# A change to a kernel

A Trainium2 kernel in raw Bass. Each change is traced through the code before it is run; then its result is given, and at the end why.

## The inputs

From the reference program:

~~~python
kernel_name = 'mk_xattn_seq_d1_seqx_r4_954da3'
~~~

The reference program's inputs, by name, type and shape:

~~~text
x: float32 [16, 112, 1024]
ctx_4096: float32 [16, 375, 1024]
L0_xattn_Wq: float32 [1024, 1024]
L0_xattn_Aq: float32 [1024, 16]
L0_xattn_Bq: float32 [16, 1024]
L0_xattn_Wk: float32 [1024, 256]
L0_xattn_Ak: float32 [1024, 16]
L0_xattn_Bk: float32 [16, 256]
L0_xattn_Wv: float32 [1024, 256]
L0_xattn_Av: float32 [1024, 16]
L0_xattn_Bv: float32 [16, 256]
L0_xattn_Wo: float32 [1024, 1024]
L0_xattn_Ao: float32 [1024, 16]
L0_xattn_Bo: float32 [16, 1024]
~~~

## The kernel

This version passes the check below. Parts that the changes do not touch are left out, as marked.

~~~python
from contextlib import ExitStack
import concourse.bass as bass
from concourse import mybir
ALU = mybir.AluOpType
ACT = mybir.ActivationFunctionType
AX = mybir.AxisListType
F32 = mybir.dt.float32
F32R = mybir.dt.float32r
B, NQ, H = 16, 112, 1024
NT = 375
NH, NKV, HD = 32, 8, 32
R = 16
LORA = 32.0 / 16.0
P = 128
KC = H // P
HALVES = 2
JH = NKV // HALVES
RH = NH // NKV
QH = RH * NQ
KVW = NKV * HD
TC = 3
TR = NT // TC
NTE = NT + 1
QG = 4
GROUPS = B // QG
SM = 1.0 / float(HD) ** 0.5
ROWS = B * NQ
OT = ROWS // P
BANK = 512
WBLK = H
assert TR * TC == NT and QH <= BANK and OT * P == ROWS and GROUPS * QG == B
STK = 3 * HD
NS = TC * JH
NN = JH * RH
STM = STK + 1
NAT = 0
STB = 2
TURN = 3
VA, VB = 4, 5
CTX = 6
DEN = 7
S_IN_DEN = (3, 5, 7, 9, 11)
# ... lines 43 to 48 stand in the diff
    + [("I", 0, 0.35), ("J", 0, 0.45)]
    + [("N", i, 0.03 + 0.052 * i) for i in range(JH * RH)] + [("M", 0, 0.90)]
    + [("E0", j, 0.62 + 0.08 * j) for j in range(JH)] + [("E1", j, 0.03 + 0.06 * j) for j in range(JH)],
    key=lambda item: item[2])
COST = {"S": QH, "P": 4 * QH, "D": 4 * QH, "N": NTE, "M": 2 * NQ, "V": 3 * KVW, "T": 2 * NT, "K": 3 * NTE,
        "W": 2 * BANK, "O": 6 * BANK}
LAG = 2
OLAG = 4
def half_order(h, has):
    dense = []
    if h == 0:
        for k in range(KC):
            dense += [("V", t, k) for t in range(TC) if "V" in has]
            dense += [("T", k - LAG, 0)] if "T" in has and k >= LAG else []
    if h == 1:
        for k in range(KC):
            dense += [("K", 0, k)] if "K" in has else []
            dense += [("T", KC - LAG + k // 2, 0)] if "T" in has and k % 2 == 0 and k // 2 < LAG else []
        dense += [("K", 1, k) for k in range(KC) if "K" in has]
    for name, first in (("W0", 0), ("W1", 4), ("W2", 8)):
        if name in has:
            for n in range(first, first + 4):
                dense += [("W", n, 0)] if n < KC else []
                dense += [("O", n - OLAG, 0)] if OLAG <= n < KC + OLAG else []
    need = {"S": "A", "P": "A", "D": "D", "A": "D", "I": "G", "J": "G", "N": "N", "M": "N", "E0": "K", "E1": "E1"}
    plan = [item for item in PLAN if need[item[0]] in has]
    order, at = [], 0
# ... lines 76 to 87 left out
def at_least(eng, sem, n):
    if not isinstance(n, int) or n > 0:
        eng.wait_ge(sem, n)
def xattn_kernel(nc, x, ctxt, Wq, Aq, Bq, Wk, Ak, Bk, Wv, Av, Bv, Wo, Ao, Bo, out):
    stack = ExitStack()
    with stack:
# ... lines 94 to 101 left out
        def place(name, shape, dt, at):
            n = 4
            for s in shape[1:]:
                n *= s
            return nc.alloc_sbuf_tensor_at(name, shape, dt, offset=at), at + (n + 31) // 32 * 32
        r_small = region(512 + 128 + 128 + 2 * NQ * 4 + 512)
        r_ab = region(2 * 4 * H)
        r_w = region(2 * KC * H * 4)
        r_kv = region(4 * KC * KVW * 4)
        r_ct = region(2 * KC * QG * NQ * 4)
        r_cin = region(TC * H * 4)
        r_ks = region(2 * NKV * NTE * 4)
        r_v = region(2 * TC * KVW * 4)
        r_x = region(QG * H * 4 + 2 * QG * QH * 4)
        at = r_small
        ident, at = place("ident", [P, P], F32, at)
        ones, at = place("ones", [TR, HD], F32, at)
        maxima, at = place("maxima", [NQ, HALVES, JH * RH], F32, at)
        neg_max, at = place("neg_max", [JH * RH, HALVES, NQ], F32R, at)
        a_in, at = place("a_in", [P, KC, R], F32, at)
        a_dup, at = place("a_dup", [P, KC, 4, 32], F32, r_ab)
        b_in, at = place("b_in", [P, H], F32, at)
        wq_hi, at = place("wq_hi", [P, KC, H], F32R, r_w)
        wq_lo, at = place("wq_lo", [P, KC, H], F32R, at)
        at = r_w
        qst = [None, None]
        for par in range(2):
            qst[par], at = place(f"q_stack{par}", [P, NKV, QH], F32R, at)
        probs, at = place("probs", [TR, TC, JH, QH], F32, at)
        prob_sum, at = place("prob_sum", [TR, JH, QH], F32, at)
        den_sb, at = place("denominators", [P, QH], F32, at)
        den_rows, at = place("den_rows", [NH, NQ], F32, at)
        inv_rows, at = place("inv_rows", [NH, NQ], F32, at)
# ... lines 135 to 137 left out
        assert at <= r_kv
        wk_hi, at = place("wk_hi", [P, KC, KVW], F32R, r_kv)
        wk_lo, at = place("wk_lo", [P, KC, KVW], F32R, at)
        wv_hi, at = place("wv_hi", [P, KC, KVW], F32R, at)
        wv_lo, at = place("wv_lo", [P, KC, KVW], F32R, at)
        xt_hi, at = place("xt_hi", [P, KC, QG * NQ], F32R, r_ct)
        xt_lo, at = place("xt_lo", [P, KC, QG * NQ], F32R, at)
        ct_hi, at = place("ct_hi", [P, KC, NTE], F32R, r_ct)
        ct_lo, at = place("ct_lo", [P, KC, NTE], F32R, r_ct + KC * QG * NQ * 4)
        ctx_in, at = place("ctx_in", [TR, TC, H], F32, r_cin)
        wo_hi, at = place("wo_hi", [P, KC, H], F32R, r_kv)
        wo_lo, at = place("wo_lo", [P, KC, H], F32R, r_ct)
        assert at <= r_ks
        kst, v_sb = [None, None], [None, None]
        at = r_ks
        for par in range(2):
            kst[par], at = place(f"k_stack{par}", [P, NKV, NTE], F32R, at)
        at = r_v
        for par in range(2):
            v_sb[par], at = place(f"v{par}", [TR, TC, KVW], F32, at)
        x_in, at = place("x_in", [NQ, QG, H], F32, r_x)
        qev_hi, at = place("q_out_hi", [P, QG, RH, NQ], F32R, at)
        qev_lo, at = place("q_out_lo", [P, QG, RH, NQ], F32R, at)
        def staging(tag, at):
# ... lines 162 to 167 left out
            b_st, at = place(f"b_stack{tag}", [P, H], F32R, at)
            return raw, wsum, a_st, b_st, at
        raw1, wsum1, ast1, bst1, at = staging("_qkv", r_ks)
        assert at <= r_x
# ... lines 172 to 184 stand in the diff
        den_scr = nc.dram_tensor("den_scratch", [NH, ROWS], F32, kind="Internal").ap()
        inv_scr = nc.dram_tensor("inv_scratch", [NH, ROWS], F32, kind="Internal").ap()
        def sem(name):
            return stack.enter_context(nc.semaphore(name))
# ... lines 189 to 198 left out
        b_hi = sem("b_hi")
        b_lo = sem("b_lo")
        folded = sem("folded")
# ... lines 202 to 208 stand in the diff
        q_done = sem("q_done")
        q_hi_set = sem("q_hi_set")
        q_lo_set = sem("q_lo_set")
        q_stored = sem("q_stored")
        ctx_loaded = sem("ctx_loaded")
        ct_turned = sem("ct_turned")
# ... lines 215 to 227 left out
        st_done = sem("st_done")
# ... lines 229 to 232 left out
        den_copied = sem("den_copied")
        den_stored = sem("den_stored")
        den_in = sem("den_in")
        inv_set = sem("inv_set")
        inv_stored = sem("inv_stored")
        attn_set = sem("attn_set")
# ... lines 239 to 246 left out
        o_added = sem("o_added")
# ... lines 248 to 251 left out
        def ct_bank(b, k):
            return NAT + k % 2 if isinstance(b, int) and b == 0 else TURN
        def q_bank(g, c):
            first = isinstance(g, int) and g == 0 and c in (2, 3)
            return CTX + c % 2 if first else DENSE + c % 2
        def natural(w):
            return w.rearrange("(k p) n -> k p n", p=P)
        W_ALL = [
            (Wq, Aq, Bq, H), (Wk, Ak, Bk, KVW), (Wv, Av, Bv, KVW), (Wo, Ao, Bo, H),
# ... lines 261 to 264 left out
        AB_LOADS = [16 * 5, 16 * 10, 16 * 15, 16 * (15 + NKV + 4)]
# ... lines 266 to 278 left out
        def w_block(w, n):
            if w == 0:
                return wq_hi[:, n, :], wq_lo[:, n, :]
            if w == W_O:
                return wo_hi[:, n, :], wo_lo[:, n, :]
            hi, lo = (wk_hi, wk_lo) if w == 1 else (wv_hi, wv_lo)
# ... lines 285 to 291 stand in the diff
            with eng.Fori(0, (B - 4) // 2) as pair:
                step(pair, 1, full)
                step(pair, 2, full)
            step(B // 2 - 2, 1, (full[0], full[1] - {"C"}))
            step(B // 2 - 1, 0, ({"A", "D", "V", "N", "E1"}, {"A", "D", "G", "N", "W0"}))
            step(B // 2 - 1, 1, ({"A", "D", "W1"}, {"A", "D", "G", "W2"}))
        def store_den(eng, n, b, h):
            eng.wait_ge(den_copied, n + 1)
            eng.dma_start(den_scr[h * NN:(h + 1) * NN, bass.ds(b * NQ, NQ)].rearrange("(j r) q -> j r q", j=JH),
                          den_sb[0:P:HD, :].rearrange("j (r q) -> j r q", r=RH)).then_inc(den_stored, 16)
        def load_den(eng, b):
            eng.dma_start(den_rows[:, :], den_scr[:, bass.ds(b * NQ, NQ)]).then_inc(den_in, 16)
        def store_inv(eng, b):
            eng.wait_ge(inv_set, b + 1)
            eng.dma_start(inv_scr[:, bass.ds(b * NQ, NQ)], inv_rows[:, :]).then_inc(inv_stored, 16)
        @block.sync
        def _(sp):
            def load_ab(w):
# ... lines 310 to 313 left out
                if w == W_O:
                    heads = A.rearrange("(g r d) e -> g d r e", g=NKV, r=RH)
                    for g in range(NKV):
                        half, j = g // JH, g % JH
                        sp.dma_start(a_in[j * HD:(j + 1) * HD, half * RH:(half + 1) * RH, :], heads[g]
# ... lines 319 to 323 left out
            def load_raw(w, n):
# ... lines 325 to 329 left out
                if w == W_O:
                    half, r = n // RH, n % RH
                    for j in range(JH):
                        row = ((half * JH + j) * RH + r) * HD
                        sp.dma_start(raw[g % 2][j * HD:(j + 1) * HD, :], W[row:row + HD, :]).then_inc(raw_in[g % 2], 16)
                elif w == 0:
                    sp.dma_start(raw[g % 2][:, :], W[n * P:(n + 1) * P, :]).then_inc(raw_in[g % 2], 16)
                else:
                    sp.dma_start(raw[g % 2][:, :].rearrange("p (k n) -> p k n", k=4),
# ... lines 339 to 355 stand in the diff
            for n in range(2):
                load_raw(1, n)
            def store_q(g, half):
                sp.wait_ge(q_lo_set, g * 2 * RH + (half + 1) * RH)
                for hl, t in ((0, qev_hi), (1, qev_lo)):
                    sp.dma_start(q_scr[hl, bass.ds(g * QG, QG), half, :, :].rearrange("b p n -> p b n"),
                                 t[:, :, :, :].bitcast(F32).rearrange("p b r q -> p b (r q)")
                                 ).then_inc(q_stored, 16)
            def next_x(g):
                sp.wait_ge(xt_turned, (g + 1) * KC)
                load_x(g + 1)
# ... lines 367 to 372 left out
            load_ctx(0)
# ... lines 374 to 380 left out
            def load_q(pair, off, h):
                b = 2 * pair + off
                for n, hl in enumerate((0, 1, 0)):
# ... lines 384 to 389 stand in the diff
                for h in range(HALVES):
                    load_q(0, off, h)
            def store_attn(b, h):
                sp.wait_ge(attn_set, 2 * b + h + 1)
                sp.dma_start(at_scr[:, h * RH:(h + 1) * RH, bass.ds(b * NQ, NQ)], attn[h][:, :, :]
                             ).then_inc(attn_stored[h], 16)
            def load_inv(t, par):
                heads = inv_scr.rearrange("(h j r) n -> j h r n", h=HALVES, j=JH)
                for j in range(JH):
                    for h in range(HALVES):
                        sp.dma_start(inv[par][j * HD:(j + 1) * HD, h * RH:(h + 1) * RH, :],
                                     heads[j, h, :, bass.ds(t * P, P)].partition_broadcast(HD)
                                     ).then_inc(inv_in[par], 16)
# ... lines 403 to 409 stand in the diff
                else:
                    sp.wait_ge(at_lo_set, t - 1)
                sp.dma_start(at_raw[par][:, :, :], at_scr[:, :, bass.ds(t * P, P)]).then_inc(at_in[par], 16)
                load_inv(t, par)
            def load_residual(pair, par):
                if not isinstance(pair, int) or pair > 0:
                    sp.wait_ge(out_stored[par], 16 * pair)
                sp.dma_start(res[par][:, :], x_rows[bass.ds((2 * pair + par) * P, P), :]).then_inc(res_in[par], 16)
            def store_tile(pair, par):
                t = 2 * pair + par
                sp.wait_ge(o_added, 2 * t + 2)
                sp.dma_start(out_rows[bass.ds(t * P, P), :], res[par][:, :]).then_inc(out_stored[par], 16)
# ... lines 422 to 430 stand in the diff
                        elif kind == "D":
                            store_den(sp, 2 * b + h - 1, b - 1 + h, 1 - h)
                            if "G" in has[h]:
                                load_den(sp, b - 1)
                        elif kind == "J":
                            store_inv(sp, b - 1)
                        elif kind == "K" and i == 1 and k == 0 and "C" in has[h]:
                            sp.wait_ge(ct_turned, (b + 3) * KC)
                            load_ctx(b + 3)
                        elif kind == "M":
                            sp.wait_ge(m_neg, 2 * (b + 1) + h + 1)
                            sp.dma_start(qst[(off + 1) % 2][STK:STM, h * JH:(h + 1) * JH, :].bitcast(F32)
                                         .rearrange("p j (r q) -> p (j r) q", r=RH),
                                         neg_max[:, h, :].bitcast(F32)).then_inc(m_in[h], 16)
                        elif kind == "W" and i + 1 in range(2, KC):
                            load_raw(W_O, i + 1)
                        elif kind == "E" and "Q" in has[h]:
                            sp.wait_ge(st_done, NS * (2 * b + h + 1))
                            load_q(pair, off + 2, h)
            def wo_factors():
# ... lines 451 to 459 stand in the diff
            with sp.Fori(0, OT // 2 - 2) as pair:
                for par in range(2):
                    load_attn(pair + 1, par)
                    store_tile(pair, par)
                    load_residual(pair + 1, par)
            for par in range(2):
                if par == 1:
                    sp.wait_ge(inv_stored, 16 * B)
                load_attn(OT // 2 - 1, par)
                store_tile(OT // 2 - 2, par)
                load_residual(OT // 2 - 1, par)
# ... lines 471 to 475 left out
        def _(pool):
# ... lines 477 to 495 left out
            for par, t in enumerate((ct_hi, ct_lo)):
                pool.memset(t[:, :, NT:NTE].bitcast(F32), 0.0).then_inc(ones_row, 1)
                pool.wait_ge(ones_row, par + 3)
            def step(pair, off, has):
                b = 2 * pair + off
                for h in range(HALVES):
                    n = 2 * b + h
                    for kind, i, k in half_order(h, has[h]):
                        if kind == "S" and i == 2 * JH - 1:
                            at_least(pool, den_done, n)
                            pool.wait_ge(exp_done, NS * n + 2 * JH)
                            pool.tensor_tensor(prob_sum[:, :, :], probs[:, 0, :, :], probs[:, 1, :, :], ALU.add
                                               ).then_inc(psum_added, 1)
                        elif kind == "S" and i == NS - 1:
                            pool.wait_ge(psum_added, 2 * n + 1)
                            pool.wait_ge(exp_done, NS * (n + 1))
                            pool.tensor_tensor(prob_sum[:, :, :], prob_sum[:, :, :], probs[:, 2, :, :], ALU.add
                                               ).then_inc(psum_added, 1)
                        elif kind == "W" and lo_by_pool(QKV_BLOCKS + i):
                            pool_lo(W_O, i)
            run_steps(pool, step, lambda: None)
        @block.tensor
        def _(pe):
# ... lines 519 to 523 left out
            def turn_a(w, bank):
                if w:
                    pe.wait_ge(w_summed, FIRST_BLOCK[w])
                pe.wait_ge(a_placed, w + 1)
                for k in range(KC):
                    mm = pe.transpose(ps[:, bank + k // 4, (k % 4) * P:(k % 4 + 1) * P],
                                      a_dup[:, k, :, :].rearrange("p a r -> p (a r)"), ident[:, :])
                mm.then_inc(a_turned, 1)
            def fold(w, n, bank):
                g = FIRST_BLOCK[w] + n
                width = W_ALL[w][3]
                a_st, b_st = (ast2, bst2) if w == W_O else (ast1, bst1)
                if n == 0:
                    pe.wait_ge(a_lo, w + 1)
                    pe.wait_ge(b_lo, w + 1)
                else:
                    pe.wait_ge(w_summed, g)
                for m in range(2):
                    if width == H:
                        mm = pe.matmul(ps[:, bank + m, :], a_st[:, n, :], b_st[:, m * BANK:(m + 1) * BANK],
                                       start=True, stop=True)
                    else:
                        for k in range(2):
                            mm = pe.matmul(ps[:, bank + m, k * KVW:(k + 1) * KVW], a_st[:, 4 * n + 2 * m + k, :],
# ... lines 548 to 555 stand in the diff
                                      ident[0:NQ, 0:NQ])
                mm.then_inc(xt_turned, 1)
            def q_piece(g, c, k):
# ... lines 559 to 566 stand in the diff
                        pe.wait_ge(xt_lo_set, g * KC + k + 1)
                    mm = q_piece(g, c, k)
                    if c == 2 * RH - 1:
                        if k == KC - 1:
                            mm.then_inc(q_done, 1)
                        if isinstance(g, int) and g == GROUPS - 1:
# ... lines 573 to 578 stand in the diff
                if k == 0:
                    pe.wait_ge(ctx_loaded, 16 * (b + 1))
                bank = ct_bank(b, k)
                if bank != TURN:
                    at_least(pe, ct_lo_set, k - 1)
                elif k == 0:
                    pe.wait_ge(k_lo_set, NKV * b)
                else:
                    pe.wait_ge(ct_lo_set, b * KC + k)
                for t in range(TC):
                    mm = pe.transpose(ps[:, bank, t * TR:(t + 1) * TR], ctx_in[:, t, k * P:(k + 1) * P],
                                      ident[0:TR, 0:TR])
                mm.then_inc(ct_turned, 1)
            def q_first(k):
                wait_lo(pe, k)
                pe.wait_ge(xt_lo_set, k + 1)
                for c in range(4):
                    mm = q_piece(0, c, k)
                    if k == KC - 1:
                        mm.then_inc(q_done, 1)
            turn_a(0, FOLD)
# ... lines 600 to 618 stand in the diff
                    q_chunk(g, c)
                pe.wait_ge(q_lo_set, g * 2 * RH + 2 * RH - 1)
            for c in range(2 * RH):
                q_chunk(GROUPS - 1, c)
            pe.wait_ge(q_lo_set, GROUPS * 2 * RH)
            wait_qkv(pe)
            pe.wait_ge(ones_row, 4)
            def step(pair, off, has):
                b = 2 * pair + off
                cur, nxt = off % 2, (off + 1) % 2
                for h in range(HALVES):
                    n = 2 * b + h
                    m = 2 * (b + 1) + h
                    for kind, i, k in half_order(h, has[h]):
                        if kind == "V":
                            if k == 0 and i == 0:
                                at_least(pe, k_lo_set, NKV * (b + 1) + JH)
                            dst = ps[0:TR, VA + i // 2, (i % 2) * KVW:(i % 2 + 1) * KVW]
                            rows = slice(i * TR, (i + 1) * TR)
# ... lines 638 to 641 left out
                            mm = pe.matmul(dst, ct_lo[:, k, rows], wv_hi[:, k, :], start=False,
                                           stop=(k == KC - 1), skip_group_check=True)
                            if k == KC - 1 and i >= 1:
                                mm.then_inc(v_done, 1)
                        elif kind == "T":
                            turn_ctx(b + 2, i)
                        elif kind == "K":
                            if k == 0:
                                at_least(pe, v_set, 2 * (b + 1) + 2)
# ... lines 651 to 654 left out
                            cols = slice(i * P, (i + 1) * P)
                            mm = mm3(ps[:, (VA, TURN)[i], 0:NTE], wk_hi[:, k, cols], wk_lo[:, k, cols],
                                     ct_hi[:, k, :], ct_lo[:, k, :], k == 0, k == KC - 1)
                            if k == KC - 1:
                                mm.then_inc(k_done, 1)
                        elif kind == "S":
# ... lines 661 to 667 left out
                            else:
                                pe.wait_ge(exp_done, NS * n + same[-1] + 1)
# ... lines 670 to 672 left out
                            pe.matmul(ps[0:TR, score_bank(i), 0:QH], kst[cur][0:STM, g, c * TR:(c + 1) * TR],
                                      qst[cur][0:STM, g, :], start=True, stop=True).then_inc(st_done, 1)
                        elif kind == "N":
# ... lines 676 to 681 left out
                            mm = pe.matmul(ps[0:NQ, NAT + i % 2, 0:NTE], qst[nxt][0:STK, g, rr * NQ:(rr + 1) * NQ],
                                           kst[nxt][0:STK, g, :], start=True, stop=True)
                            mm.then_inc(nat_done, 1)
# ... lines 685 to 688 left out
                        elif kind == "P":
                            pe.wait_ge(exp_done, NS * n + JH * (i + 1))
# ... lines 691 to 693 left out
                            for j in range(JH):
                                g = h * JH + j
                                mm = pe.matmul(ps[HD * j:HD * (j + 1), CTX, 0:QH],
                                               v_sb[cur][:, i, g * HD:(g + 1) * HD], probs[:, i, j, :],
                                               start=(i == 0), stop=(i == TC - 1))
                            mm.then_inc(pv_done, 1)
                        elif kind == "D":
                            denominators(n - 1)
                        elif kind == "W":
                            if i == 0:
                                pe.wait_ge(v_set, 2 * B)
                            fold(W_O, i, FOLD_O)
                        elif kind == "O":
                            if i == 0:
                                pe.wait_ge(at_lo_set, 1)
                                pe.wait_ge(m_neg, 2 * B)
                            wait_lo(pe, QKV_BLOCKS + i)
                            for m in range(2):
                                o_piece(0, m, i, NAT).then_inc(o_done, 1) if i == KC - 1 else o_piece(0, m, i, NAT)
            def o_piece(par, m, k, bank):
                cols = slice(m * BANK, (m + 1) * BANK)
                return mm3(ps[:, bank + m, :], at_hi[par][:, k, :], at_lo[par][:, k, :],
                           wo_hi[:, k, cols], wo_lo[:, k, cols], k == 0, k == KC - 1)
            def denominators(n):
                pe.wait_ge(psum_added, 2 * n + 2)
                for j in range(JH):
                    mm = pe.matmul(ps[HD * j:HD * (j + 1), DEN, 0:QH], ones[:, :], prob_sum[:, j, :],
                                   start=True, stop=True)
                mm.then_inc(den_done, 1)
            def wo_factors():
                turn_a(W_O, CTX)
            run_steps(pe, step, wo_factors)
            denominators(2 * B - 1)
            def tile(pair, par):
# ... lines 728 to 736 stand in the diff
            with pe.Fori(1, OT // 2) as pair:
                tile(pair, 0)
                tile(pair, 1)
        @block.scalar
        def _(act):
            def ab_hi(w, bank):
# ... lines 743 to 745 left out
                at_least(act, folded, FIRST_BLOCK[w])
                act.activation(b_st[:, 0:width], b_in[:, 0:width], ACT.Copy).then_inc(b_hi, 1)
                act.wait_ge(a_turned, w + 1)
                act.activation(a_st[:, :, :].rearrange("p k n -> p (k n)"),
                               ps[:, bank:bank + 2, :].rearrange("p a n -> p (a n)"), ACT.Copy, scale=LORA
                               ).then_inc(a_hi, 1)
            def block_hi(w, n):
                g = FIRST_BLOCK[w] + n
                act.wait_ge(w_summed, g + 1)
                hi, lo = w_block(w, n)
                act.activation(hi, (wsum2 if w == W_O else wsum1)[g % 2][:, :], ACT.Copy).then_inc(w_hi, 1)
            def x_hi(g, k):
                act.wait_ge(xt_turned, g * KC + k + 1)
                act.activation(xt_hi[:, k, :], ps[:, NAT + k % 2, 0:QG * NQ], ACT.Copy).then_inc(xt_hi_set, 1)
            def q_hi(g, c):
                if c % RH == 0:
                    at_least(act, q_stored, 32 * (2 * g + c // RH))
                act.wait_ge(q_done, g * 2 * RH + c + 1)
                act.activation(qev_hi[:, :, c % RH, :],
                               ps[:, q_bank(g, c), 0:QG * NQ].rearrange("p (b q) -> p b q", b=QG), ACT.Copy
                               ).then_inc(q_hi_set, 1)
            def ctx_hi(b, k):
                act.wait_ge(ct_turned, b * KC + k + 1)
                act.activation(ct_hi[:, k, 0:NT], ps[:, ct_bank(b, k), 0:NT], ACT.Copy).then_inc(ct_hi_set, 1)
            def k_hi(b, par, half, j):
                act.wait_ge(k_done, 2 * b + half + 1)
                at_least(act, st_done, NS * (2 * (b - 2) + half + 1))
                for quad in range(2):
                    op = act.activation(kst[par][HD * quad:HD * (quad + 1), half * JH + j, :],
                                        ps[HD * j:HD * (j + 1), (VA, TURN)[half], 0:NTE], ACT.Copy)
                op.then_inc(k_hi_set, 1)
            ab_hi(0, FOLD)
# ... lines 778 to 797 stand in the diff
                for k in range(KC):
                    x_hi(g + 1, k)
                q_hi(g, 2 * RH - 1)
            for c in range(2 * RH - 1):
                q_hi(GROUPS - 1, c)
            for k in range(KC):
                ctx_hi(0, k)
            q_hi(GROUPS - 1, 2 * RH - 1)
            def step(pair, off, has):
                b = 2 * pair + off
                cur, nxt = off % 2, (off + 1) % 2
                for h in range(HALVES):
                    n = 2 * b + h
                    m = 2 * (b + 1) + h
                    for kind, i, k in half_order(h, has[h]):
# ... lines 813 to 818 left out
                        elif kind == "T":
                            ctx_hi(b + 2, i)
                        elif kind == "E0":
                            k_hi(b + 2, cur, 0, i)
                        elif kind == "E1":
                            k_hi(b + 1, nxt, 1, i)
                        elif kind == "S":
                            c, j = i // JH, i % JH
                            act.wait_ge(st_done, NS * n + i + 1)
                            at_least(act, pv_done, 3 * n + c - 2)
                            at_least(act, psum_added, 2 * n - (1 if c < 2 else 0))
                            act.activation(probs[:, c, j, :], ps[0:TR, score_bank(i), 0:QH], ACT.Exp, scale=SM
                                           ).then_inc(exp_done, 1)
                        elif kind == "D":
                            copy_den(n - 1)
                        elif kind == "M":
                            act.wait_ge(m_turned, m + 1)
                            at_least(act, m_in[h], 16 * (b + 1))
                            act.activation(neg_max[:, h, :], ps[0:JH * RH, NAT, 0:NQ], ACT.Copy, scale=-1.0
# ... lines 838 to 845 stand in the diff
                act.activation(den_sb[:, :], ps[:, DEN, 0:QH], ACT.Copy).then_inc(den_copied, 1)
            def split(pair, par):
                t = 2 * pair + par
                act.wait_ge(at_normal, t + 1)
                at_least(act, o_done, 2 * (t - 1))
                act.activation(at_hi[par][:, :, :], at_raw[par][:, :, :], ACT.Copy).then_inc(at_hi_set, 1)
            def wo_factors():
                act.wait_ge(q_stored, GROUPS * HALVES * 32)
                ab_hi(W_O, CTX)
# ... lines 855 to 861 stand in the diff
            with act.Fori(1, OT // 2) as pair:
                split(pair, 0)
                split(pair, 1)
        @block.vector
        def _(dve):
            dve.memset(a_dup[:, :, :, :].rearrange("p k a r -> p (k a r)"), 0.0).then_inc(a_placed_pad, 1)
            dve.wait_ge(a_placed_pad, 1)
            def ab_place(w):
                dve.wait_ge(ab_in, AB_LOADS[w])
                at_least(dve, a_turned, w)
                for quad in range(4):
                    op = dve.tensor_copy(a_dup[:, :, quad, 0:R], a_in[:, :, :])
                op.then_inc(a_placed, 1)
            def ab_lo(w, bank):
# ... lines 876 to 881 left out
                for quad in (1, 3):
                    rows = slice(32 * quad, 32 * quad + 32)
                    st = a_st[rows, :, :].rearrange("p k n -> p (k n)")
                    op = dve.scalar_tensor_tensor(out=st, in0=ps[rows, bank:bank + 2, :].rearrange("p a n -> p (a n)"),
                                                  scalar=LORA, in1=st, op0=ALU.mult, op1=ALU.subtract)
                op.then_inc(a_lo, 1)
            def block_sum(w, n, bank):
                g = FIRST_BLOCK[w] + n
                raw, wsum = (raw2, wsum2) if w == W_O else (raw1, wsum1)
                dve.wait_ge(folded, g + 1)
                dve.wait_ge(raw_in[g % 2], RAW_LOADS[g])
                if g >= 2:
                    wait_lo(dve, g - 2)
                if w == 0:
                    for m in range(2):
                        cols = slice(m * BANK, (m + 1) * BANK)
                        op = dve.tensor_tensor(
                            wsum[g % 2][:, cols].rearrange("p (r j d) -> p j r d", r=RH, j=JH),
                            ps[:, bank + m, :].rearrange("p (j r d) -> p j r d", j=JH, r=RH),
                            raw[g % 2][:, cols].rearrange("p (j r d) -> p j r d", j=JH, r=RH), ALU.add)
                else:
                    op = dve.tensor_tensor(wsum[g % 2][:, :], ps[:, bank:bank + 2, :].rearrange("p a n -> p (a n)"),
                                           raw[g % 2][:, :], ALU.add)
                op.then_inc(w_summed, 1)
            def block_lo(w, n):
                g = FIRST_BLOCK[w] + n
                if lo_by_pool(g):
                    return
                dve.wait_ge(w_hi, g + 1)
                hi, lo = w_block(w, n)
                dve.tensor_tensor(lo, (wsum2 if w == W_O else wsum1)[g % 2][:, :], hi, ALU.subtract
                                  ).then_inc(w_lo[0], 1)
            def x_lo(g, k):
                dve.wait_ge(xt_hi_set, g * KC + k + 1)
                dve.tensor_tensor(xt_lo[:, k, :], ps[:, NAT + k % 2, 0:QG * NQ], xt_hi[:, k, :], ALU.subtract
                                  ).then_inc(xt_lo_set, 1)
            def q_lo(g, c):
                dve.wait_ge(q_hi_set, g * 2 * RH + c + 1)
                dve.tensor_tensor(qev_lo[:, :, c % RH, :],
                                  ps[:, q_bank(g, c), 0:QG * NQ].rearrange("p (b q) -> p b q", b=QG),
                                  qev_hi[:, :, c % RH, :], ALU.subtract).then_inc(q_lo_set, 1)
# ... lines 923 to 926 left out
            def k_lo(b, par, half, j):
                dve.wait_ge(k_hi_set, NKV * b + half * JH + j + 1)
                dve.tensor_tensor(kst[par][2 * HD:3 * HD, half * JH + j, :],
                                  ps[HD * j:HD * (j + 1), (VA, TURN)[half], 0:NTE],
                                  kst[par][0:HD, half * JH + j, :], ALU.subtract).then_inc(k_lo_set, 1)
            ab_place(0)
            ab_lo(0, FOLD)
            for k in range(KC):
                x_lo(0, k)
                block_sum(0, k, FOLD)
                if k:
# ... lines 938 to 961 stand in the diff
                for k in range(KC):
                    x_lo(g + 1, k)
                q_lo(g, 2 * RH - 1)
            for c in range(2 * RH - 1):
                q_lo(GROUPS - 1, c)
            for k in range(KC):
                ctx_lo(0, k)
            q_lo(GROUPS - 1, 2 * RH - 1)
            ab_place(W_O)
            def invert(b):
                dve.wait_ge(den_in, 16 * (b + 1))
                at_least(dve, inv_stored, 16 * b)
                dve.reciprocal(inv_rows[:, :], den_rows[:, :]).then_inc(inv_set, 1)
            def copy_attn(b, n, h):
                dve.wait_ge(pv_done, TC * (n + 1))
                at_least(dve, attn_stored[h], 16 * b)
                dve.tensor_copy(attn[h][:, :, :].rearrange("p r q -> p (r q)"), ps[:, CTX, 0:QH]
                                ).then_inc(attn_set, 1)
            def step(pair, off, has):
                b = 2 * pair + off
                cur = off % 2
                for h in range(HALVES):
                    n = 2 * b + h
                    m = 2 * (b + 1) + h
                    for kind, i, k in half_order(h, has[h]):
                        if kind == "T":
                            ctx_lo(b + 2, i)
                        elif kind == "E0":
                            k_lo(b + 2, cur, 0, i)
                        elif kind == "E1":
                            k_lo(b + 1, (off + 1) % 2, 1, i)
                        elif kind == "N":
                            dve.wait_ge(nat_done, NN * m + i + 1)
                            dve.tensor_reduce(maxima[:, h, i:i + 1], ps[0:NQ, NAT + i % 2, 0:NT], AX.X,
                                              ALU.max).then_inc(max_done, 1)
                        elif kind == "I":
                            invert(b - 1)
                        elif kind == "A":
                            copy_attn(b - 1 + h, n - 1, 1 - h)
# ... lines 1001 to 1009 stand in the diff
                dve.tensor_tensor(at_raw[par][:, :, :], at_raw[par][:, :, :], inv[par][:, :, :], ALU.mult
                                  ).then_inc(at_normal, 1)
            def split(pair, par):
                dve.wait_ge(at_hi_set, 2 * pair + par + 1)
                dve.tensor_tensor(at_lo[par][:, :, :], at_raw[par][:, :, :], at_hi[par][:, :, :], ALU.subtract
                                  ).then_inc(at_lo_set, 1)
            def add_residual(pair, par):
                t = 2 * pair + par
                dve.wait_ge(res_in[par], 16 * (pair + 1))
# ... lines 1019 to 1032 stand in the diff
                add_residual(0, par)
                split(1, par)
            with dve.Fori(1, OT // 2 - 1) as pair:
                for par in range(2):
                    normalise(pair + 1, par)
                    add_residual(pair, par)
                    split(pair + 1, par)
# ... lines 1040 to 1043 left out
_OUTS = [((B, NQ, H), 'float32')]
# ... lines 1045 to 1061 left out
~~~

## The check

Each version is built for the chip and then run in the instruction-level simulator with its race detector on. The run must end, and the outputs must be finite and agree with the reference within bounds. A version can fail by a data race, a semaphore race, a deadlock, NaN or inf, wrong values, a read of memory that it has not written, or a refusal by the build. The simulator fills memory that was never written with NaN and refuses most reads of bytes that still belong to an earlier tile. The race detector takes semaphore waits and drains, with what follows from them, as order. Queue order serves between TensorE's matmuls and transposes, except in the row-tile case below; on another engine it does not order a compute instruction's write after an earlier compute instruction's read, whatever the distance. It also counts as data races, when nothing orders them, two engines on one PSUM bank and 32-partition quadrant, reads included; two matmuls from different row tiles of one tiling mode into one bank and quadrant; and two Pool instructions in which different Q7 cores both read or both write the same 16 partitions, the cores being counted from each operand's start partition. A wait on an engine's compute instruction covers its earlier compute instructions. Most reads of SBUF or PSUM bytes last written under another tensor's name are refused, padding included.

## Change 1, to the kernel above

~~~diff
--- before.py
+++ after.py
@@ -43,6 +43,7 @@
 FOLD = 2
 FOLD_O = 4
 DENSE = 4
+OUT = (4, 6)
 PLAN = sorted(
     [("S", i, 0.01 + 0.07 * i) for i in range(TC * JH)]
     + [("P", 0, 0.31), ("P", 1, 0.59), ("P", 2, 0.94), ("A", 0, 0.04), ("D", 0, 0.05)]
@@ -172,13 +173,19 @@
         raw2, wsum2, ast2, bst2, at = staging("_o", r_x)
         assert at <= top[0]
         at_raw, at_hi, at_lo, inv, res = ([None, None] for _ in range(5))
-        for par in range(2):
-            at = r_w + par * NKV * QH * 4
-            at_raw[par], at = place(f"attn_rows{par}", [P, KC, P], F32, at)
-            at_hi[par], at = place(f"attn_hi{par}", [P, KC, P], F32R, at)
-            at_lo[par], at = place(f"attn_lo{par}", [P, KC, P], F32R, at)
-            res[par], at = place(f"residual{par}", [P, H], F32, r_ks + par * NKV * NTE * 4)
-            inv[par], at = place(f"inv_tile{par}", [P, KC, P], F32, at)
+        at_raw[0], at = place("attn_rows0", [P, KC, P], F32, r_ab)
+        inv[0], at = place("inv_tile0", [P, KC, P], F32, at)
+        assert at <= r_w
+        at_hi[0], at = place("attn_hi0", [P, KC, P], F32R, max(r_cin, r_ct + KC * H * 4))
+        at_lo[0], at = place("attn_lo0", [P, KC, P], F32R, at)
+        assert at <= r_ks
+        at_raw[1], at = place("attn_rows1", [P, KC, P], F32, r_w)
+        at_hi[1], at = place("attn_hi1", [P, KC, P], F32R, at)
+        at_lo[1], at = place("attn_lo1", [P, KC, P], F32R, at)
+        assert at <= r_w + NKV * QH * 4
+        inv[1], at = place("inv_tile1", [P, KC, P], F32, r_ks)
+        res[1], at = place("residual1", [P, H], F32, at)
+        res[0], at = place("residual0", [P, H], F32, r_ks + NKV * NTE * 4)
         ps = stack.enter_context(nc.psum_tensor("ps", [P, 8, BANK], F32))
         q_scr = nc.dram_tensor("q_scratch", [2, B, HALVES, P, QH], F32, kind="Internal").ap()
         at_scr = nc.dram_tensor("attn_scratch", [P, KC, ROWS], F32, kind="Internal").ap()
@@ -202,7 +209,7 @@
         w_summed = sem("w_summed")
         w_hi = sem("w_hi")
         w_lo = [sem("w_lo_dve"), sem("w_lo_pool")]
-        x_loaded = sem("x_loaded")
+        x_loaded = [sem("x_loaded0"), sem("x_loaded1")]
         xt_turned = sem("xt_turned")
         xt_hi_set = sem("xt_hi_set")
         xt_lo_set = sem("xt_lo_set")
@@ -285,7 +292,7 @@
             return (t[:, 4 * n:4 * n + 4, :].rearrange("p k n -> p (k n)") for t in (hi, lo))
         def run_steps(eng, step, wo_factors):
             full = ({"A", "D", "V", "T", "N", "Q", "E1"}, {"A", "D", "G", "T", "K", "C", "N", "Q"})
-            step(-1, 0, (set(), {"K", "C"}))
+            step(-1, 0, (set(), {"K"}))
             step(-1, 1, ({"V", "T", "N", "E1"}, {"T", "K", "C", "N"}))
             wo_factors()
             step(0, 0, (full[0] - {"D"}, full[1] - {"G"}))
@@ -339,17 +346,22 @@
                                  W[n * 4 * P:(n + 1) * 4 * P, :].rearrange("(k p) n -> p k n", p=P)
                                  ).then_inc(raw_in[g % 2], 16)
             def load_x(g):
-                sp.dma_start(x_in[:, :, :], x[bass.ds(g * QG, QG), :, :].rearrange("b q n -> q b n")
-                             ).then_inc(x_loaded, 16)
+                for half in range(2):
+                    load_x_half(g, half)
+            def load_x_half(g, half):
+                cols = slice(half * H // 2, (half + 1) * H // 2)
+                sp.dma_start(x_in[:, :, cols], x[bass.ds(g * QG, QG), :, cols].rearrange("b q n -> q b n")
+                             ).then_inc(x_loaded[half], 16)
             def load_ctx(b):
                 sp.dma_start(ctx_in[:, :, :],
                              ctxt[bass.ds(b, 1), :, :].rearrange("b (t p) n -> p (b t) n", p=TR)
                              ).then_inc(ctx_loaded, 16)
             sp.wait_ge(zeroed, 1)
             load_ab(0)
+            load_x_half(0, 0)
             load_raw(0, 0)
             load_raw(0, 1)
-            load_x(0)
+            load_x_half(0, 1)
             for n in range(2, KC):
                 load_raw(0, n)
             load_ab(1)
@@ -384,6 +396,8 @@
                     sp.dma_start(qst[off % 2][32 * n:32 * n + HD, h * JH:(h + 1) * JH, :].bitcast(F32),
                                  q_scr[hl, bass.ds(b, 1), h, :, :].rearrange("b (j d) n -> d (b j) n", d=HD)
                                  ).then_inc(q_in[h][off % 2], 16)
+            sp.wait_ge(ct_turned, KC)
+            load_ctx(1)
             sp.wait_ge(q_stored, GROUPS * HALVES * 32)
             sp.wait_ge(q_done, GROUPS * 2 * RH)
             for off in range(2):
@@ -403,7 +417,6 @@
             def load_attn(pair, par):
                 t = 2 * pair + par
                 if isinstance(pair, int) and pair == 0:
-                    sp.wait_ge(st_done, 2 * NS * (B - 1 + par))
                     for h in range(HALVES):
                         sp.wait_ge(attn_stored[h], 16 * 3)
                     sp.wait_ge(inv_stored, 16 * 3)
@@ -422,9 +435,12 @@
             def step(pair, off, has):
                 b = 2 * pair + off
                 for h in range(HALVES):
+                    if "W0" in has[h]:
+                        load_attn(0, 0)
                     if "W1" in has[h]:
-                        load_attn(0, 0)
-                        load_residual(0, 0)
+                        sp.wait_ge(st_done, NS * 2 * (B - 1))
+                        load_attn(0, 1)
+                        load_residual(0, 1)
                     for kind, i, k in half_order(h, has[h]):
                         if kind == "A":
                             store_attn(b - 1 + h, 1 - h)
@@ -451,9 +467,9 @@
                 load_raw(W_O, 0)
                 load_raw(W_O, 1)
             run_steps(sp, step, wo_factors)
-            load_attn(0, 1)
-            load_residual(0, 1)
             store_attn(B - 1, 1)
+            sp.wait_ge(st_done, NS * 2 * B)
+            load_residual(0, 0)
             for h in range(HALVES):
                 sp.wait_ge(attn_stored[h], 16 * B)
             sp.wait_ge(inv_stored, 16 * (B - 1))
@@ -548,8 +564,8 @@
                                            b_st[:, 0:KVW], start=True, stop=True)
                 mm.then_inc(folded, 1)
             def turn_x(g, k):
-                if k == 0:
-                    pe.wait_ge(x_loaded, 16 * g + 16)
+                if k in (0, KC // 2):
+                    pe.wait_ge(x_loaded[k // (KC // 2)], 16 * g + 16)
                 at_least(pe, xt_lo_set, g * KC + k - 1)
                 for b in range(QG):
                     mm = pe.transpose(ps[:, NAT + k % 2, b * NQ:(b + 1) * NQ], x_in[:, b, k * P:(k + 1) * P],
@@ -559,8 +575,10 @@
                 cols = slice(c * P, (c + 1) * P)
                 return mm3(ps[:, q_bank(g, c), 0:QG * NQ], wq_hi[:, k, cols], wq_lo[:, k, cols],
                            xt_hi[:, k, :], xt_lo[:, k, :], k == 0, k == KC - 1)
-            def q_chunk(g, c):
-                if c >= 1:
+            def q_chunk(g, c, after={}):
+                if isinstance(g, int) and g == 0 and c in (4, 5):
+                    pe.wait_ge(q_lo_set, c - 3)
+                elif c >= 1:
                     pe.wait_ge(q_lo_set, g * 2 * RH + c - 1)
                 for k in range(KC):
                     if c == 0:
@@ -573,6 +591,8 @@
                             turn_ctx(0, k)
                         else:
                             turn_x(g + 1, k)
+                    if k in after:
+                        after[k]()
                 if c < 2 * RH - 1:
                     mm.then_inc(q_done, 1)
             def turn_ctx(b, k):
@@ -600,19 +620,16 @@
             for k in range(KC):
                 turn_x(0, k)
                 fold(0, k, FOLD)
-                if k:
-                    q_first(k - 1)
+                if k >= 2:
+                    q_first(k - 2)
+            q_first(KC - 2)
             q_first(KC - 1)
             turn_a(1, FOLD)
             q_chunk(0, 4)
             fold(1, 0, FOLD)
-            q_chunk(0, 5)
-            fold(1, 1, FOLD)
-            turn_a(2, FOLD)
-            q_chunk(0, 6)
-            fold(2, 0, FOLD)
-            q_chunk(0, 7)
-            fold(2, 1, FOLD)
+            q_chunk(0, 5, {4: lambda: fold(1, 1, FOLD)})
+            q_chunk(0, 6, {1: lambda: turn_a(2, FOLD)})
+            q_chunk(0, 7, {0: lambda: fold(2, 0, FOLD), 5: lambda: fold(2, 1, FOLD)})
             pe.wait_ge(q_lo_set, 2 * RH - 1)
             with pe.Fori(1, GROUPS - 1) as g:
                 for c in range(2 * RH):
@@ -728,9 +745,13 @@
                 t = 2 * pair + par
                 pe.wait_ge(at_lo_set, t + 1)
                 for m in range(2):
-                    at_least(pe, o_added, 2 * t + m - 1)
+                    if isinstance(pair, int) and pair == 0:
+                        pe.wait_ge(attn_set, 2 * B)
+                        pe.wait_ge(den_copied, 2 * B)
+                    else:
+                        pe.wait_ge(o_added, 2 * t + m - 3)
                     for k in range(KC):
-                        mm = o_piece(par, m, k, DENSE)
+                        mm = o_piece(par, m, k, OUT[par])
                     mm.then_inc(o_done, 1)
             wait_lo(pe, FIRST_BLOCK[4] - 1)
             tile(0, 1)
@@ -778,20 +799,21 @@
             for k in range(KC):
                 x_hi(0, k)
                 block_hi(0, k)
+            q_hi(0, 0)
+            q_hi(0, 1)
             ab_hi(1, FOLD)
-            for c in range(4):
+            for c in range(2, 5):
                 q_hi(0, c)
-            q_hi(0, 4)
             block_hi(1, 0)
+            block_hi(1, 1)
             q_hi(0, 5)
-            block_hi(1, 1)
             ab_hi(2, FOLD)
             q_hi(0, 6)
-            block_hi(2, 0)
             for k in range(KC):
                 x_hi(1, k)
+                if k in (0, 5):
+                    block_hi(2, k // 5)
             q_hi(0, 7)
-            block_hi(2, 1)
             with act.Fori(1, GROUPS - 1) as g:
                 for c in range(2 * RH - 1):
                     q_hi(g, c)
@@ -838,8 +860,10 @@
                                            ).then_inc(m_neg, 1)
                         elif kind == "W":
                             block_hi(W_O, i)
-                        elif kind == "O" and i == 0:
-                            split(0, 0)
+                            if i == 2:
+                                split(0, 0)
+                        elif kind == "O" and i == 2:
+                            split(0, 1)
             def copy_den(n):
                 act.wait_ge(den_done, n + 1)
                 at_least(act, den_stored, 16 * n)
@@ -855,7 +879,6 @@
             run_steps(act, step, wo_factors)
             copy_den(2 * B - 1)
             store_den(act, 2 * B - 1, B - 1, 1)
-            split(0, 1)
             act.wait_ge(den_stored, 16 * 2 * B)
             load_den(act, B - 1)
             store_inv(act, B - 1)
@@ -938,24 +961,24 @@
                     block_lo(0, k - 1)
             block_lo(0, KC - 1)
             ab_place(1)
+            q_lo(0, 0)
+            q_lo(0, 1)
             ab_lo(1, FOLD)
-            for c in range(5):
+            for c in range(2, 5):
                 q_lo(0, c)
-            block_sum(1, 0, FOLD)
-            block_lo(1, 0)
+            for n in range(2):
+                block_sum(1, n, FOLD)
+                block_lo(1, n)
+            ab_place(2)
             q_lo(0, 5)
-            block_sum(1, 1, FOLD)
-            block_lo(1, 1)
-            ab_place(2)
             ab_lo(2, FOLD)
             q_lo(0, 6)
-            block_sum(2, 0, FOLD)
-            block_lo(2, 0)
             for k in range(KC):
                 x_lo(1, k)
+                if k in (0, 5):
+                    block_sum(2, k // 5, FOLD)
+                    block_lo(2, k // 5)
             q_lo(0, 7)
-            block_sum(2, 1, FOLD)
-            block_lo(2, 1)
             with dve.Fori(1, GROUPS - 1) as g:
                 for c in range(2 * RH - 1):
                     q_lo(g, c)
@@ -1001,9 +1024,12 @@
                         elif kind == "W":
                             block_sum(W_O, i, FOLD_O)
                             block_lo(W_O, i)
-                        elif kind == "O" and i == 0:
-                            normalise(0, 0)
-                            split(0, 0)
+                            if i == 2:
+                                normalise(0, 0)
+                                split(0, 0)
+                        elif kind == "O" and i == 2:
+                            normalise(0, 1)
+                            split(0, 1)
             def normalise(pair, par):
                 dve.wait_ge(at_in[par], 16 * (pair + 1))
                 dve.wait_ge(inv_in[par], 16 * NKV * (pair + 1))
@@ -1019,14 +1045,12 @@
                 for m in range(2):
                     dve.wait_ge(o_done, 2 * t + m + 1)
                     part = res[par][:, m * BANK:(m + 1) * BANK]
-                    bank = NAT if isinstance(pair, int) and t == 0 else DENSE
+                    bank = NAT if isinstance(pair, int) and t == 0 else OUT[par]
                     dve.tensor_tensor(part, ps[:, bank + m, :], part, ALU.add).then_inc(o_added, 1)
             def wo_factors():
                 ab_lo(W_O, CTX)
             run_steps(dve, step, wo_factors)
             copy_attn(B - 1, 2 * B - 1, 1)
-            normalise(0, 1)
-            split(0, 1)
             invert(B - 1)
             for par in range(2):
                 normalise(1, par)
~~~

### Trace

1. The diff in order.
- `OUT = (4, 6)`: output bank pairs.
- SBUF places for `at_raw`, `at_hi`, `at_lo`, `inv` and `res` move.
- `x_loaded` becomes two semaphores.
- `run_steps`: "C" leaves `step(-1, 0, ...)`.
- SP: `load_x` splits by columns; `load_ctx(1)` moves ahead of the q_stored waits.
- SP tail: `load_attn(0, 0)` goes to W0; `load_attn(0, 1)` and `load_residual(0, 1)` to W1; `load_residual(0, 0)` to the end.
- PE: `turn_x` waits per half; `q_chunk` gains a bank wait and `after`; `q_first` lags by two; folds move inside chunks.
- PE `tile`: new banks and waits.
- ACT and DVE: front order changes; splits and normalises move to W i=2 and O i=2; `add_residual` uses `OUT[par]`.

2. Places. `r_ab` is 8192 B: `at_raw[0]` (4096) covers `a_dup`, `inv[0]` (4096) covers `b_in`, and the end meets `r_w`. `r_ct` is 2·8·448·4 = 28672 B and `wo_lo` is 32768 B, so `at_hi[0]` starts at about `r_cin`+4096. Two tiles end at `r_cin`+12288, which is `r_ks`; the assert permits equality. `at_raw[1]`, `at_hi[1]` and `at_lo[1]` take 12288 of the 14336 B of `qst[0]`. `inv[1]` and `res[1]` take 8192 of the 12032 B of `kst[0]`; `res[0]` takes 4096 B of `kst[1]`. Everything fits, with no pair of new tiles overlapping.

3. Does `load_attn(0, 0)` overwrite `a_dup` or `b_in` while live? It is issued at b=14, h=1. The last `a_dup` reader is `turn_a(W_O, CTX)` and the last `b_in` readers are `ab_hi` and `ab_lo`, all in `wo_factors` before `step(0, 0)`. SP waits `attn_stored[h]` ≥ 48. That follows `attn_set` on DVE, after `pv_done`, after PE's wait on `exp_done` from ACT. All three engines are therefore past `wo_factors`, which closes it.

4. Is the scratch ready? Rows 0..255 span b=0..2 (112 each), so 48 on `attn_stored` and `inv_stored` suffices. `copy_attn` waits `attn_stored[h]` ≥ 16·b and `invert` waits `inv_stored` ≥ 16·b, so one transfer per semaphore is in flight and partial counts cannot mislead. The Trainium skill's DMA page says only the full count means landed.

5. Do `at_hi[0]` and `at_lo[0]` race with `ctx_in`? The last `turn_ctx` is b+2=15 at b=13; the last load is `load_ctx(15)` at b=12. ACT's `ctx_hi(15, 7)` waited for `ct_turned` = 128, and DVE follows ACT, before W i=2 at b=14. They are ordered.

6. `load_attn(0, 1)` over `qst[0]` and `kst[0]`: the wait is `st_done` ≥ NS·30, so n=0..29, through b=14. N at b=13 read `qst[0]` for b=14; N at b=14 reads `qst[1]`. The M row DMA at b=14 targets `qst[1]`. `load_q` at b=13 fills b=15, parity 1. No user of parity 0 remains. `res[0]` on `kst[1]` waits `st_done` ≥ NS·32, so b=15 is finished too.

7. Can the moved work block in a circle? At W i=2, ACT runs `block_hi` then `split(0, 0)`, waiting `at_normal` ≥ 1; DVE runs `block_sum`, `block_lo`, `normalise(0, 0)`, then `split`. SP issued the load at the start of that half. O i=2 lies in W1 (W6, then O2); SP issued `load_attn(0, 1)` at its start, waiting only for scores of b=14. Nothing there depends on later SP work. PE's O i=0 needs `at_lo_set` 1, met in W0.

8. Output banks. O for t=0 uses banks 0, 1. `tile(0, 1)` uses 6, 7: `attn_set` ≥ 32 ends DVE's reads of CTX and `den_copied` ≥ 32 ends ACT's read of DEN. `tile(1, 0)`, t=2, uses 4, 5 and waits `o_added` ≥ 1, 2. Is that a wait for the wrong bank? Banks 4, 5 last held folds, and `block_sum(W_O, 7)` precedes `add_residual(0, 0)` on DVE, so that wait covers them. For t=3, `o_added` ≥ 3+m is exactly the add of t=1. In general 2(t−2)+m+1 = 2t+m−3, t=13 included (23+m). `add_residual` picks NAT only for t=0, matching PE.

9. Tail order. ACT's split of t waits `o_done` ≥ 2(t−1), the two matmul groups of t−2. SP's load of t waits `at_lo_set` ≥ t−1, the split of t−2, which frees `at_raw` and `inv`. DVE: `copy_attn`, `invert(15)`, `normalise(1, 0)`, `add_residual(0, 0)`. SP issues `load_attn(1, 0)` before `store_tile(0, 0)`, so there is no circle.

10. Front banks. `q_chunk(0, 4)` writes bank 4 after `q_lo_set` ≥ 1 (c=0 read), and `q_chunk(0, 5)` bank 5 after 2. c=6 waits 5 and c=7 waits 6, the earlier users of 4 and 5. c=2, 3 sit in 6, 7. DVE issues `q_lo` in increasing c, so the counts name the right chunks. `q_first(k - 2)` ends with k=6 and 7 explicitly: all eight run.

11. Folds in chunks. `fold(1, 1)` after k=4 of c=5 waits `w_summed` 9, from `block_sum(1, 0)`, which needs `fold(1, 0)`, `q_lo(0, 4)` and SP's `load_raw(1, 0)`. `turn_a(2)` in c=6 waits `w_summed` 10 and `a_placed` 3; DVE's `ab_place(2)` precedes `q_lo(0, 5)`. In c=7, k=0: q_piece, `turn_x(1, 0)`, `fold(2, 0)`; ACT and DVE mirror with x then block 0, later x5 then block 1. `turn_x(1, 5)` needs `xt_lo_set` 12, `x_lo(1, 3)`. Folds use banks 2, 3, while the open group is in 4 or 5, so its bits survive. `mm` in `q_chunk` is still the last q_piece when `q_done` rises.

12. x halves: `turn_x` waits index 0 at k=0 and 1 at k=4; columns 0..511 feed k=0..3. `next_x` reloads after all eight turns. For `load_ctx(1)`, `ct_turned` ≥ 8 equals the old (b+3)·KC with b=−2; the `q_stored` wait that follows shows every `store_q` is already issued, so SP cannot starve `q_hi`. The raw and A/B load order for block 2 sits in lines left out; the printed order does not show a circle.

13. Weighing: the riskiest new access is `tile(0, 1)` into banks 6, 7, closed by `pe.wait_ge(attn_set, 2 * B)` and `pe.wait_ge(den_copied, 2 * B)`. Next is the early write over `qst[0]`, closed by the `st_done` wait. No fault was found; the residue is the unprinted SP load order. The version is expected to pass.

Verdict before the run: it passes the check (chance of passing: 85 in 100).

### Result

The version failed with a data race.

~~~text
RaceCondition: Single-core race (core 0)
WRITE(den_rows_63) without proper synchronization with prior op READ(den_rows_63) which is DVE instruction #951, but this WRITE is only synchronized with DVE instructions through #950. The current op is SDMA packets on HWDGE queue of Activation (qActDynamicHW) engines 0,1,2,3,4,5,6,7,8,9,10,11,12,13,14,15 (#1 on engine 0).
Prior Instruction I-7002 : DVE Reciprocal wait:S[inv_stored]>=224 out=[dt.float32@inv_rows_64_set:[[112, 32], [1, 112]]] in=[dt.float32@den_rows_63_set:[[112, 32], [1, 112]]]  update:S[inv_set]++1
Current Instruction I-5817 : ACT DMACopy wait:S[den_stored]>=512 out=[dt.float32@den_rows_63_set:[[112, 32], [1, 112]]] in=[dt.float32@den_scratch_set+1680:[[1792, 32], [1, 112]]] queue=qActDynamicHW mode=Copy oob_is_err=True cce_op=AluOpType.bypass single_packet=False ant_dge_precooked=True  update:S[den_in]+=16
~~~

## Trying a fix

The ACT DMA `load_den(act, B - 1)`, whose wait is `den_stored` >= 512 = 16·2·16, overwrites `den_rows` while DVE #951 may still read it; ordering reaches only #950. That Reciprocal waits `inv_stored` >= 224 = 16·14, so it is `invert(14)`, item "I" of b=15, h=1. Before the change, `split(0, 1)` stood before the load and waited for `normalise(0, 1)`, which DVE ran after all its steps, hence after `invert(14)`. The change moved both to O i=2 in W1, b=15, h=0, one half earlier. `den_stored` never passes through that reciprocal. Earlier loads stay ordered because SP's own `store_inv` waits `inv_set`; ACT has no such wait. The repair must make ACT wait for `invert(14)`: `inv_set` >= B - 1 = 15, directly before the load, leaving the moved split in place.

~~~diff
--- before.py
+++ after.py
@@ -881,4 +881,5 @@
             store_den(act, 2 * B - 1, B - 1, 1)
             act.wait_ge(den_stored, 16 * 2 * B)
+            act.wait_ge(inv_set, B - 1)
             load_den(act, B - 1)
             store_inv(act, B - 1)
~~~

`invert(b)` raises `inv_set` to b+1, so 15 means that the read by `invert(14)` is over; its earlier `den_in` >= 240 wait also orders the new `den_in` increment. No circle is seen: `invert(14)` needs SP's `load_den(sp, 14)` and `store_inv(sp, 13)`, neither of which depends on ACT's tail. The sixteenth increment comes only after this load. The remaining risk is a second tail fault that this race hid; the printed waits on banks and tiles appear to hold. Chance of passing: 90 in 100.

The patched version passed the check.

The run confirms that the added wait orders the last load after the read of batch 14 and that no further fault shows in the check; the patched version was not run on a chip. It cures the fault, and the early splits stay. It gives up only letting that load start before `invert(14)` ends. One correction: "ACT has no such wait" is too broad, since `store_inv(act, B - 1)` waits `inv_set` >= 16, but after the load.

## Why change 1 failed

The deciding rule is the check's: a write must follow another engine's read through a wait or what follows from one. Before the change, ACT's `at_normal` >= 2 wait, inside `split(0, 1)` ahead of the load, supplied that order. After it the same wait still precedes the load, but `normalise(0, 1)`, which raises that count, now runs before `invert(14)` on DVE, so the wait no longer covers the read. The Trainium skill's architecture page calls unsynchronised concurrent access to the same memory a real hazard, so a chip could corrupt batch 14's inverses if DVE lags.

The trace in hindsight. Step 9 is where the fault was missed. It lists "DVE: `copy_attn`, `invert(15)`, `normalise(1, 0)`" but never walks ACT's tail, from which the diff removes `split(0, 1)`. Step 1 records only that splits and normalises move, and does not list that the second `at_normal` increment now comes before `invert(14)`. Step 7 tested the moved calls for a circle alone and did not ask what order their old place had given.

The printed lines were enough to see it: between the end of ACT's steps and `load_den(act, B - 1)`, the remaining waits concern denominator copies and stores, and none concerns `invert`, the reader of `den_rows`. Step 13's claim that only the unprinted SP load order was left to doubt is therefore false. The bank counts of steps 8 and 10 and the space sums of step 2 hold on a recount.

To carry over. When a change moves an instruction that raises a semaphore to an earlier point, list the instructions that it no longer follows, because a wait on its count ceases to cover them. For each later access, on any engine, that relied on that cover, check that another wait, or what follows from one, still supplies the order.
